# A change to a kernel

A Trainium2 kernel in raw Bass. Each change is traced through the code before it is run; then its result is given, and at the end why.

## The inputs

From the reference program:

~~~python
kernel_name = 'mk_early_fusion_d1_tok_img512_r4_7e329e'
~~~

The reference program's inputs, by name, type and shape:

~~~text
x: float32 [8, 1, 128, 128]
txt: float32 [8, 128, 128]
L0_tok_W1_w: float32 [128, 256]
L0_tok_W1_b: float32 [128]
L0_tok_W1_sw: float32 [128, 256]
L0_tok_W1_sb: float32 [128]
L0_tok_W2_w: float32 [128, 256]
L0_tok_W2_b: float32 [128]
L0_tok_W2_sw: float32 [128, 256]
L0_tok_W2_sb: float32 [128]
L0_tok_W3_w: float32 [128, 128]
L0_tok_W3_b: float32 [128]
L0_tok_eps_in1: float32 [256]
L0_tok_eps_out1: float32 [128]
L0_tok_eps_in2: float32 [256]
L0_tok_eps_out2: float32 [128]
L0_attn_Wq: float32 [128, 256]
L0_attn_bq: float32 [256]
L0_attn_Wk: float32 [128, 256]
L0_attn_bk: float32 [256]
L0_attn_Wv: float32 [128, 128]
L0_attn_bv: float32 [128]
L0_ffn_gate_w: float32 [8, 128]
L0_ffn_w1: float32 [8, 512, 128]
L0_ffn_w2: float32 [8, 128, 512]
L0_ffn_w3: float32 [8, 512, 128]
L0_ffn_sw1: float32 [512, 128]
L0_ffn_sw2: float32 [128, 512]
~~~

## The kernel

This version passes the check below. Parts that the changes do not touch are left out, as marked.

~~~python
import math
import numpy as np
import concourse.bass as bass
from concourse import mybir
from contextlib import ExitStack
B, IMG_SIDE, PATCH = 8, 128, 16
SIDE = IMG_SIDE // PATCH
N_IMG, N_TXT = SIDE * SIDE, 128
SEQ = N_IMG + N_TXT
D = 128
T = B * SEQ // 128
PAIRS = B // 2
TJ = 3
PT = TJ * 128
HEADS, DH = 8, 16
HS = 2 * HEADS
HSC = 8
LAM = 0.5
KC = PATCH * PATCH // 128
E, I = 8, 512
IC = I // 128
SLOT_TILES = (B * SEQ + E * 127) // 128
EPS = 1e-5
NPART = 3
Q_PARTS = (0, 1, 2, 0, 1, 0)
K_PARTS = (2, 1, 0, 1, 0, 0)
Q_COPIES = ((48, 0, 32), (80, 0, 16))
K_COPIES = ((48, 16, 32), (80, 32, 16))
SROWS = 16 * len(K_PARTS)
SHALF = SEQ - 128
# ... lines 31 to 33 left out
HB = XW + D
NSEP = 7
# ... lines 36 to 42 stand in the diff
    at, out = 0, {}
    for name, n in cols.items():
        out[name] = slice(at, at + n)
        at += n
    return out, at
def build_kernel(nc, xT, txt, wn, npack, rows, wpack, cpack, w13, w2, out):
    F32, BF16 = mybir.dt.float32, mybir.dt.bfloat16
    I32, U32 = mybir.dt.int32, mybir.dt.uint32
    ALU, ACT, AX = mybir.AluOpType, mybir.ActivationFunctionType, mybir.AxisListType
# ... lines 52 to 57 left out
    with ctx:
        def sb(name, shape, dt=F32):
            return ctx.enter_context(nc.sbuf_tensor(name, shape, dt))
        def sem(name):
            return ctx.enter_context(nc.semaphore(name))
        s_banks = ctx.enter_context(nc.psum_tensor("s_banks", [128, 4, 512], F32))
        bank = [s_banks[:, i, :] for i in range(4)] + [ctx.enter_context(nc.psum_tensor(f"bank{i}", [128, 512], F32)) for i in range(4, 8)]
        NST = 3
        SF = HS * PT // 2
# ... lines 67 to 80 left out
        def W(name):
            return wp_sb[:, WC[name]]
# ... lines 83 to 86 left out
        ident = C("ident")
# ... lines 88 to 90 left out
        wq_s = sb("wq_s", [128, 2 * D])
        hv = sb("hv", [128, T])
        wt = free_k[:, 2048:2304].rearrange("p (c n) -> p c n", c=KC)
        w1n = free_k[:, 2304:2560].rearrange("p (c n) -> p c n", c=KC)
# ... lines 95 to 102 stand in the diff
        gm = free_q[:, 1024:1536]
        ex = free_q[:, 1536:2048]
# ... lines 105 to 109 left out
        stats = sb("stats", [128, T, 6])
        mv = sb("mv", [128, T, 2])
        ve = sb("ve", [128, T])
        rstd = sb("rstd", [128, T])
        ln_u = sb("ln_u", [128, T])
        ln_b = sb("ln_b", [128, T])
        NF = 4
        NW = 3
        f_ring = sb("f_ring", [128, NF, PT])
        r1, r1v = sb("r1", [128, PT]), sb("r1v", [128, PT])
        parts = sb("parts", [128, NF, NPART, PT], BF16)
# ... lines 121 to 123 left out
        q_st, k_st = [[stacks[:, (2 * i + m) * 2 * SF:(2 * i + m + 1) * 2 * SF].rearrange("p (g t) -> p g t", g=HS) for i in range(NST)] for m in range(2)]
        vaug = sb("vaug", [128, T, HEADS, 32])
        smax = sb("smax", [128, 2, TJ, HS])
        mx_r = sb("mx_r", [128, TJ, HSC])
        mx_s = sb("mx_s", [128, 2, TJ, NPART, HSC], BF16)
# ... lines 129 to 135 stand in the diff
        o2 = sb("o2", [128, TJ * D])
        lg = sb("lg", [128, T, E])
# ... lines 138 to 181 left out
        assert spaces["stack"][1] <= 2 * SF and spaces["exp"][1] <= 2 * GH * 2 * SEQ
# ... lines 183 to 189 stand in the diff
        dve_step, pool_step = sem("dve_step"), sem("pool_step")
        diag_done, eo_mm = sem("diag_done"), sem("eo_mm")
        noisy = sem("noisy")
        tok_mm = sem("tok_mm")
        inner_done, mr_done, rec_done = sem("inner_done"), sem("mr_done"), sem("rec_done")
        ex_done = sem("ex_done")
        act_done = sem("act_done")
        h_mm = sem("h_mm")
        hn_ready, hn_act = sem("hn_ready"), sem("hn_act")
# ... lines 199 to 201 left out
        bq_done = sem("bq_done")
        misc_ready = sem("misc_ready")
        out_read = sem("out_read")
        f_done = sem("f_done")
        hi_done, mid_done = sem("hi_done"), sem("mid_done")
        split_done = [sem(f"split_done{i}") for i in range(NF)]
        part_ld = [[sem(f"part_ld{i}{c}") for c in range(2)] for i in range(NST)]
        stack_ld = [[sem(f"stack_ld{i}{c}") for c in range(2)] for i in range(NST)]
        max_ld = [[sem(f"max_ld{i}{c}") for c in range(2)] for i in range(NST)]
        init_done = sem("init_done")
        late_max = [sem(f"late_max{i}") for i in range(3)]
# ... lines 213 to 219 stand in the diff
        st_ready, exp_done = sem("st_ready"), sem("exp_done")
# ... lines 221 to 234 left out
        CASTS = 3
# ... lines 236 to 244 stand in the diff
            outs = [("out", p - 1, j) for j in range(TJ)] if p >= 1 else []
# ... lines 246 to 251 left out
        misc_no = {item: n for n, item in enumerate(misc_order)}
        SH_BANKS = (0, 2, 3, 4, 5)
        last_bank = 6 + misc_no[("hnT", 0, 3)] % 2
        SY_BANKS = (13 - last_bank, last_bank, 0)
        UP_BANKS, XT_BANK, Y_BANKS, RANK_BANK = ((2, 3), (4, 5)), 1, (6, 7), 1
# ... lines 257 to 272 stand in the diff
        ORDER = (0, 2, 1)
        def batches(j):
            return {0: [(0, 128, 0)], 1: [(0, SHALF, 0), (SHALF, 128 - SHALF, 1)], 2: [(0, 128, 1)]}[j]
        def copies(n):
            return n + 2
        def tok_bank(i, m):
# ... lines 279 to 292 stand in the diff
            h_txt = h[:, :, :].rearrange("p (a j) d -> p a j d", j=TJ)
            txt_v = txt.rearrange("(a j) n d -> n a j d", j=2)
            sp.dma_start(np_sb[:, :], npack).then_inc(ld_np, 16)
            sp.dma_start(c_sb[:, 0:256], cpack[:, 0:256]).then_inc(ld_id, 16)
            sp.dma_start(wn_sb, wn).then_inc(ld_wn, 16)
# ... lines 298 to 300 left out
            sp.dma_start(c_sb[:, 256:CN], cpack[:, 256:CN]).then_inc(ld_c, 16)
            sp.dma_start(wp_sb[:, :], wpack).then_inc(ld_wp, 16)
            sp.dma_start(rows_sb[:, :, :], rows.to_broadcast([128, 2, 128])).then_inc(ld_rows, 16)
            for j in range(2):
                sp.dma_start(h_txt[:, 1:PAIRS, 2 * j, :], txt_v[:, 1:PAIRS, j, :]).then_inc(ld_txt[1], 16)
# ... lines 306 to 326 stand in the diff
                for st, copies in ((q_st[b], Q_COPIES), (k_st[b], K_COPIES)):
                    for to, at, n in copies:
                        sp.dma_start(st[to:to + n, HSC * ch:HSC * (ch + 1), :], st[at:at + n, HSC * ch:HSC * (ch + 1), :]).then_inc(stack_ld[b][ch], 16)
# ... lines 330 to 351 stand in the diff
                gather_parts(p, 1)
                copy_blocks(p, 1)
                if p == 2:
                    sp.wait_ge(zero_done, 1)
                    sp.dma_start(hx_dram[0:1, :], empty[0:1, 0:XW]).then_inc(rows_st, 16)
# ... lines 357 to 375 left out
            for tc in range(3):
                sp.wait_ge(sh_add, tc + 1)
                sp.dma_start(hb_v[:, 4 * tc:4 * tc + 4, XW:HB], h[:, 4 * tc:4 * tc + 4, :]).then_inc(base_st, 16)
        @block.gpsimd
        def _(pool):
            steps = [0]
            def link(ins):
# ... lines 383 to 405 stand in the diff
                link(pool.tensor_tensor(r1[:, :], f, pr[:, 0, :], ALU.subtract))
                pool.tensor_scalar(pr[:, 1, :], r1[:, :], 1.0, 0.0, ALU.mult, ALU.add).then_inc(mid_done, 1)
                pool.wait_ge(mid_done, r - ACT_SPLITS + 1)
                pool.tensor_tensor(pr[:, 2, :], r1[:, :], pr[:, 1, :], ALU.subtract).then_inc(split_done[r % NF], 1)
                pool.wait_ge(split_done[r % NF], r // NF + 1)
# ... lines 411 to 419 left out
            link(pool.tensor_scalar(hnj[:, :, 0, D], hnj[:, :, 0, D], 1.0, float(N_IMG), ALU.mult, ALU.add))
            link(pool.tensor_scalar(hnj[0:N_IMG, :, 1, D], hnj[0:N_IMG, :, 1, D], 1.0, -float(N_TXT), ALU.mult, ALU.add))
# ... lines 422 to 449 stand in the diff
            def load_late_max(p, ch):
                pool.wait_ge(mx_evac, 2 * p + ch + 1)
                if p >= NST:
                    pool.wait_ge(st_ready, TJ * HEADS * (p - NST + 1))
# ... lines 454 to 489 left out
                pool.wait_ge(stored[i], 16 * len(range(i, SLOT_TILES, NY)))
# ... lines 491 to 505 stand in the diff
                act.wait_ge(lnb_done, k)
                for t in ts:
                    act.activation(hn[:, t, 0:D], h[:, t, :], ACT.Identity, bias=ln_b[:, t:t + 1], scale=rstd[:, t:t + 1]).then_inc(hn_act, 1)
            def copy_hnT(n):
                if n >= PAIRS:
                    act.wait_ge(misc_ready, misc_no[("hnT", 0, n - PAIRS)] + 1)
                else:
                    act.wait_ge(tr_done, copies(n))
                c = PT * (n % PAIRS)
                src = mbank(("hnT", 0, n - PAIRS)) if n >= PAIRS else bank[(5, 4)[n % 2]]
                act.activation(hnT[:, c:c + PT], src[:, 0:PT], ACT.Copy).then_inc(hnT_done, 1)
# ... lines 517 to 520 left out
            def copy_hnT0_img():
                act.wait_ge(tr_done, 2)
# ... lines 523 to 563 stand in the diff
                act.wait_ge(av_done, 3 * (half + 1))
                if half >= 2 and half % 2 == 0 and bb == 0:
# ... lines 566 to 610 stand in the diff
                for hd in range(HEADS):
# ... lines 612 to 660 left out
        def _(dve):
# ... lines 662 to 666 left out
            def step(ins):
                steps[0] += 1
                ins.then_inc(dve_step, 1)
                return steps[0]
            def rsqrt_steps(y, v, u):
                yield dve.tensor_scalar(y.bitcast(I32), v.bitcast(I32), -0.5, float(0x5F3759DF), ALU.mult, ALU.add)
                for _ in range(3):
                    yield dve.tensor_tensor(u, v, y, ALU.mult)
                    yield dve.scalar_tensor_tensor(u, u, -0.5, y, ALU.mult, ALU.mult)
                    yield dve.scalar_tensor_tensor(y, u, 1.5, y, ALU.add, ALU.mult)
# ... lines 677 to 699 left out
            def ln_bias(sl):
                dve.scalar_tensor_tensor(ln_b[:, sl], mv[:, sl, 0], -1.0, rstd[:, sl], ALU.mult, ALU.mult).then_inc(lnb_done, 1)
# ... lines 702 to 705 left out
            def norm_steps(sl):
                n = step(dve.tensor_scalar(ve[:, sl], mv[:, sl, 1], EPS, None, ALU.add))
                yield
                dve.wait_ge(dve_step, n)
                for ins in rsqrt_steps(rstd[:, sl], ve[:, sl], ln_u[:, sl]):
                    n = step(ins)
                    yield
                    dve.wait_ge(dve_step, n)
            for m, (bb, ss) in enumerate((("b1", "sb1"), ("b2", "sb2"))):
# ... lines 715 to 720 stand in the diff
                for kc in range(KC):
                    n = step(dve.scalar_tensor_tensor(wt[:, kc, :], bank[6][:, 128 * m:128 * (m + 1)], noise[:, 2 * m + kc:2 * m + kc + 1],
# ... lines 723 to 751 left out
            def image_tokens(i):
                a0, n = ((0, 1), (1, 1), (2, PAIRS - 2))[i]
                dve.wait_ge(h_mm, i + 1)
                pb = peb[:, :].rearrange("p (a d) -> p a d", a=1).to_broadcast([128, n, D])
                src = bank[5] if i == 2 else bank[4]
                at = D * (2 * i if i < 2 else 1)
                return step(dve.tensor_tensor(hj[:, a0:a0 + n, 1, :], src[:, at:at + n * D].rearrange("p (a d) -> p a d", a=n), pb, ALU.add))
            def take_v(p):
                item = ("proj", p, 4)
                dve.wait_ge(misc_ready, misc_no[item] + 1)
# ... lines 762 to 772 stand in the diff
                dve.wait_ge(s_ready, g + 1)
                if p >= 2 and g % (TJ * HEADS) == 0:
# ... lines 775 to 777 left out
            def split_steps(p, ch):
# ... lines 779 to 783 left out
                src = smax[:, p % 2, :, HSC * ch:HSC * (ch + 1)]
# ... lines 785 to 818 left out
                def wide(ap):
                    return ap.rearrange("p (t a) -> p t a", a=1).to_broadcast([128, n, E])
# ... lines 821 to 841 left out
            def ln_scale(t0, t1):
                ln_rstd(slice(t0, t1))
# ... lines 844 to 850 stand in the diff
            n = step(dve.tensor_tensor(peb[:, :], C("pe"), rows_sb[:, 0, :], ALU.add))
            next(norm_txt, None)
            dve.wait_ge(dve_step, n)
            def image_norm():
# ... lines 855 to 859 left out
                dve.wait_ge(dve_step, n)
                n = step(dve.bn_aggr(mv[:, 1, :], stats[:, 1, :]))
# ... lines 862 to 878 stand in the diff
            text = text_steps()
# ... lines 880 to 902 stand in the diff
                n = step(dve.scalar_tensor_tensor(inner[:, c], tok_bank(2, 0), bn_[:, 0:1], inner[:, c], ALU.add, ALU.mult))
                yield
                dve.wait_ge(dve_step, n)
# ... lines 906 to 949 stand in the diff
                        for i in range(TJ):
# ... lines 951 to 955 left out
                        if hd % 4 == 3:
                            splitting = split_steps(p + 1, hd // 4)
# ... lines 958 to 1057 left out
        def _(pe):
# ... lines 1059 to 1065 left out
            def gates(i, m):
                c = GROUPS[i]
                pe.wait_ge(ld_xr if i else ld_x, 16)
                pe.wait_ge(noisy, m + 2)
                for kc in range(KC):
                    ins = pe.matmul(tok_bank(i, m), (w1n, w2n)[m][:, kc, :], x_sb[:, kc, c], start=(kc == 0), stop=(kc == KC - 1))
                ins.then_inc(tok_mm, 1)
            def image_tokens(i):
                pe.wait_ge(act_done, i + 1)
                pe.wait_ge(ld_wp, 16)
                for a in ((0,), (1,), range(2, PAIRS))[i]:
                    dst = bank[5][:, D * (a - 1):D * a] if i == 2 else bank[4][:, 2 * D * a:2 * D * a + D]
                    ins = pe.matmul(dst, g_sb[:, 128 * a:128 * (a + 1)], W("w3"), start=True, stop=True)
                ins.then_inc(h_mm, 1)
            def transposes(n):
                if n == 1:
# ... lines 1082 to 1088 stand in the diff
                    pe.wait_ge(hnT_done, copies(n - 2))
                if n >= PAIRS:
                    wait_bank(("hnT", 0, n - PAIRS))
                dst = mbank(("hnT", 0, n - PAIRS)) if n >= PAIRS else bank[(5, 4)[n % 2]]
# ... lines 1093 to 1100 left out
            def transposes0_img():
                pe.wait_ge(hn_ready, 3)
# ... lines 1103 to 1121 stand in the diff
                n = misc_no[item]
                if n >= 2:
                    pe.wait_ge(*evacuated(misc_order[n - 2]))
            def proj(p, n):
                tok = slice(PT * p, PT * (p + 1))
                pe.wait_ge(hnT_done, copies(p))
                item = ("proj", p, n)
                wait_bank(item)
                if n < 4:
                    pe.matmul(mbank(item)[:, 0:PT], weight_of(n), hnT[:, tok], start=True, stop=True).then_inc(misc_ready, 1)
                    return
# ... lines 1133 to 1152 stand in the diff
            def score(p, hd, i):
                g = TJ * (HEADS * p + hd) + i
# ... lines 1155 to 1164 left out
            def max_rows(p, ch):
                item = ("max", p, ch)
                pe.wait_ge(cast_done, CASTS)
                pe.wait_ge(mx_split, 2 * p + ch + 1)
                wait_bank(item)
                for j in range(TJ):
                    ins = pe.matmul(mbank(item)[0:NPART * HSC, 128 * j:128 * (j + 1)], mx_s[:, ch, j, :, :].rearrange("p s g -> p (s g)"), ident_b[:, :],
                                    start=True, stop=True)
                ins.then_inc(misc_ready, 1)
            def score_t(p, hd, i):
                g = TJ * (HEADS * p + hd) + i
# ... lines 1176 to 1182 stand in the diff
                    pe.wait_ge(s_max, TJ * HEADS)
# ... lines 1184 to 1272 left out
            gates(0, 0)
            gates(0, 1)
# ... lines 1275 to 1320 stand in the diff
                for hd in range(HEADS):
# ... lines 1322 to 1452 left out
    npack = np.concatenate([n[k] for k in N_COLS], axis=1)
    rows = np.stack([g("tok_W3_b"), g("attn_bv")])[None]
# ... lines 1455 to 1481 left out
~~~

## The check

Each version is built for the chip and then run in the instruction-level simulator with its race detector on. The run must end, and the outputs must be finite and agree with the reference within bounds. A version can fail by a data race, a semaphore race, a deadlock, NaN or inf, wrong values, a read of memory that it has not written, or a refusal by the build. The simulator fills memory that was never written with NaN and refuses most reads of bytes that still belong to an earlier tile.

## Change 1, to the kernel above

~~~diff
--- before.py
+++ after.py
@@ -36,7 +36,7 @@
 T_EARLY = 6
 NO_TOKEN = 4096.0
 GROUPS = (slice(0, 2 * N_IMG), slice(2 * N_IMG, 4 * N_IMG), slice(4 * N_IMG, B * N_IMG))
-LN_FIRST, LN_TEXT, LN_LAST = (3, 4, 5), (6, 8, 9, 11), (7, 10)
+LN_FIRST, LN_REST = (3, 4, 5), (6, 7, 8, 9, 10, 11)
 MISH_TOP = (math.exp(20.0) + 2.0) * math.exp(20.0)
 N_COLS = dict(ei1=KC, ei2=KC, eo1=1, eo2=1, b1=1, sb1=1, b2=1, sb2=1, bq=2, bk=2)
 def columns(cols):
@@ -95,8 +95,8 @@
         w2n = free_k[:, 2560:2816].rearrange("p (c n) -> p c n", c=KC)
         bn_ = sb("bn_", [128, 2])
         bq4 = sb("bq4", [128, 2])
-        bqw4 = sb("bqw4", [128, 2, 2])
-        bw = sb("bw", [128, 2, 4])
+        bw, bqw4, bkw = [sb(n, [128, w]) for n, w in (("bw", 4), ("bqw4", 2), ("bkw", 4))]
+        rows_of = sb("rows_of", [128, 2])
         peb = sb("peb", [128, 128])
         g_sb = free_q[:, 0:512]
         inner = free_q[:, 512:1024]
@@ -129,7 +129,14 @@
         mx_p = sb("mx_p", [NPART * HSC, 2, PT], BF16)
         GH = TJ * HEADS // 2
         p_ring = sb("p_ring", [128, 2, GH, 2, SEQ])
-        qk_wide = p_ring[:, 0, :, :, :].rearrange("p g s q -> p (g s q)")[:, 0:2 * (HS // 4) * PT].rearrange("p (m u t) -> p m u t", m=2, u=HS // 4)
+        EARLY_Q = 2 * PT
+        EARLY_K = EARLY_Q + HS // 4 * PT
+        early = p_ring[:, 0, :, :, :].rearrange("p g s q -> p (g s q)")
+        q_rows = early[:, 0:EARLY_Q].rearrange("p (c t) -> p c t", c=2)
+        k_rows = early[:, EARLY_Q:EARLY_K].rearrange("p (u t) -> p u t", u=HS // 4)
+        wq_rows, wk_rows = [early[:, EARLY_K + 256 * m:EARLY_K + 256 * (m + 1)].rearrange("p (c n) -> p c n", c=2) for m in range(2)]
+        early_parts = p_ring[:, 1, :, :, :].rearrange("p g s q -> p (g s q)")[:, 0:4 * NPART * PT // 2].bitcast(BF16)\
+            .rearrange("p (n s t) -> p n s t", n=4, s=NPART)
         oT = sb("oT", [128, 2, 2, PT])
         rs = sb("rs", [128, TJ, HS])
         o1 = sb("o1", [128, TJ, HS, DH])
@@ -183,7 +190,7 @@
         ld_x, ld_xr, ld_wn, ld_rows, ld_wp, ld_c, ld_id, ld_np = [sem(f"ld_{n}") for n in ("x", "xr", "wn", "rows", "wp", "c", "id", "np")]
         ld_txt = [sem("ld_txt0"), sem("ld_txt1")]
         cast_done = sem("cast_done")
-        bw_zero, ld_bw = sem("bw_zero"), sem("ld_bw")
+        ld_bw, rows_done, w_rows_done = sem("ld_bw"), sem("rows_done"), sem("w_rows_done")
         wq_done = sem("wq_done")
         wide_done, rest_done, hi_act, mid_act = [sem(n) for n in ("wide_done", "rest_done", "hi_act", "mid_act")]
         w_ld, w_cp = sem("w_ld"), sem("w_cp")
@@ -213,7 +220,7 @@
         def max_loaded(p, ch):
             i = 2 * (p - 2) + ch - 1
             return (late_max[i], 16) if i >= 0 else (max_ld[p % NST][ch], 16)
-        ones_done = sem("ones_done")
+        ones_done, ones_late = sem("ones_done"), sem("ones_late")
         v_done = sem("v_done")
         s_ready, s_max = sem("s_ready"), sem("s_max")
         mx_evac, mx_split = sem("mx_evac"), sem("mx_split")
@@ -236,9 +243,8 @@
         STACK_DMAS = len(Q_COPIES) + len(K_COPIES)
         def proj_items(p):
             return [("proj", p, n) for n in range(5)]
-        WIDE = [("wide", u, m) for u in range(HS // 4) for m in range(2)]
-        ROWS0 = [("proj", 0, n) for n in range(5)]
-        misc_order = WIDE[0:2] + ROWS0[0:1] + WIDE[2:4] + ROWS0[1:4] + WIDE[4:6] + ROWS0[4:5] + proj_items(1)[0:2] + WIDE[6:8] + [("max", 0, 0)] + proj_items(1)[2:5]
+        ROWS0 = [("rows", c, m) for c in range(2) for m in range(2)]
+        misc_order = ROWS0[0:2] + proj_items(0)[0:2] + ROWS0[2:4] + proj_items(1)[0:2] + proj_items(0)[2:5] + proj_items(1)[2:4] + [("max", 0, 0), ("proj", 1, 4)]
         for p in range(PAIRS):
             ahead = proj_items(p + 2) if p + 2 < PAIRS else []
             misc_order += ahead[0:2] + [("max", p, 1)] + ahead[2:5]
@@ -257,16 +263,26 @@
         LAST_UP = [UP_BANKS[1][(SLOT_TILES - 1 + i) % 2] for i in range(2)]
         TURN_HEADS = (3, 4, 7)
         OUT_HEADS = (3, 3, 4)
+        TURNS0 = (0, 1, 4, 5, 2, 3, 6, 7)
+        ACT_SPLITS = len(TURNS0)
+        def turn(r):
+            return TURNS0.index(r) if r < ACT_SPLITS else r
+        def parts_of(r):
+            k = turn(r)
+            return early_parts[:, k - NF, :, :] if NF <= k < ACT_SPLITS else parts[:, k % NF, :, :]
+        def slot_sent(r):
+            was = TURNS0[r - ACT_SPLITS] if r < ACT_SPLITS + NF else r - NF
+            return part_ld[was // 4 % NST][was % 4 // 2], 16 * 2 * NPART * (was // 4 // NST + 1)
         def av_head(half):
             return 2 if half == 2 * PAIRS - 2 else 4 * (half % 2) + 3
         def mbank(item):
             return bank[6 + misc_no[item] % 2]
         def evacuated(item):
             kind, p, n = item
-            if kind == "wide":
-                return wide_done, 2 * p + n + 1
+            if kind == "rows":
+                return wide_done, 3 * p + (3 if n else 1)
             if kind == "proj":
-                return (f_done, 4 * p + n + 1) if n < 4 else (v_done, p + 1)
+                return (f_done, turn(4 * p + n) + 1) if n < 4 else (v_done, p + 1)
             if kind == "hnT":
                 return hnT_done, copies(PAIRS + n)
             return (mx_evac, 2 * p + n + 1) if kind == "max" else (out_read, TJ * p + n + 1)
@@ -279,14 +295,12 @@
             if i == 2:
                 return bank[5][:, 256 * m:256 * (m + 1)]
             return bank[2 * i + m][:, 0:128]
-        ACT_SPLITS = 8
         def hi_of(r):
-            return (hi_act, r + 1) if r < ACT_SPLITS else (hi_done, r - ACT_SPLITS + 1)
+            return (hi_act, turn(r) + 1) if r < ACT_SPLITS else (hi_done, r - ACT_SPLITS + 1)
         def mid_of(r):
-            return (mid_act, r + 1) if r < ACT_SPLITS else (mid_done, r - ACT_SPLITS + 1)
-        def pair0_tile(g):
-            u, i = divmod(g, 2 * TJ)
-            return u, 2 * u + i % 2, i // 2
+            return (mid_act, turn(r) + 1) if r < ACT_SPLITS else (mid_done, r - ACT_SPLITS + 1)
+        def low_of(r):
+            return split_done[turn(r) % NF], turn(r) // NF + 1
         block = ctx.enter_context(nc.Block())
         @block.sync
         def _(sp):
@@ -306,21 +320,19 @@
             def ones_rows(b):
                 v = k_st[b][SROWS:SROWS + NPART, :, :].rearrange("p g t -> p (g t)").rearrange("p (a c) -> p a c", c=128)
                 o = ones_b[SROWS:SROWS + NPART, :].rearrange("p (a c) -> p a c", a=1).to_broadcast([NPART, HS * PT // 128, 128])
-                sp.dma_start(v, o).then_inc(ones_done, 16)
+                sp.dma_start(v, o).then_inc(ones_done if b < 2 else ones_late, 16)
             def gather_parts(p, ch):
                 b = p % NST
                 if p >= NST:
                     sp.wait_ge(st_ready, TJ * HEADS * (p - NST + 1))
-                for m, st, order in ((0, q_st[b], Q_PARTS), (1, k_st[b], K_PARTS)):
+                todo = [(part, m) for m in range(2) for part in range(NPART)]
+                for part, m in sorted(todo) if p < 2 else todo:
+                    st, order = ((q_st[b], Q_PARTS), (k_st[b], K_PARTS))[m]
                     r = 4 * p + 2 * ch + m
-                    for part in range(NPART):
-                        j = order.index(part)
-                        if part < 2:
-                            sp.wait_ge(*(hi_of, mid_of)[part](r))
-                        else:
-                            sp.wait_ge(split_done[r % NF], r // NF + 1)
-                        sp.dma_start(st[16 * j:16 * (j + 1), HSC * ch:HSC * (ch + 1), :].rearrange("p g t -> p (g t)"),
-                                     parts[:, r % NF, part, :]).then_inc(part_ld[b][ch], 16)
+                    j = order.index(part)
+                    sp.wait_ge(*(hi_of, mid_of, low_of)[part](r))
+                    sp.dma_start(st[16 * j:16 * (j + 1), HSC * ch:HSC * (ch + 1), :].rearrange("p g t -> p (g t)"),
+                                 parts_of(r)[:, part, :]).then_inc(part_ld[b][ch], 16)
             def copy_blocks(p, ch):
                 b = p % NST
                 sp.wait_ge(part_ld[b][ch], 16 * 2 * NPART * (p // NST + 1))
@@ -330,22 +342,27 @@
             sp.wait_ge(cast_done, CASTS)
             ones_rows(0)
             ones_rows(1)
-            for ch in range(2):
-                gather_parts(0, ch)
-                copy_blocks(0, ch)
-            sp.wait_ge(h_mm, 3)
-            ones_rows(2)
             def load_max(p, ch):
                 sp.wait_ge(mx_evac, 2 * p + ch + 1)
                 if p >= NST:
                     sp.wait_ge(st_ready, TJ * HEADS * (p - NST + 1))
                 sp.dma_start(q_st[p % NST][SROWS:SROWS + NPART, HSC * ch:HSC * (ch + 1), :].rearrange("p g t -> p (g t)"), mx_p[:, ch, :])\
                     .then_inc(max_ld[p % NST][ch], 16)
-            for ch in range(2):
-                gather_parts(1, ch)
-                copy_blocks(1, ch)
+            gather_parts(0, 0)
+            gather_parts(1, 0)
+            copy_blocks(0, 0)
+            copy_blocks(1, 0)
+            gather_parts(0, 1)
+            load_max(0, 0)
+            gather_parts(1, 1)
+            copy_blocks(0, 1)
+            load_max(0, 1)
+            copy_blocks(1, 1)
+            sp.wait_ge(h_mm, 3)
+            ones_rows(2)
             for p in range(2, PAIRS):
-                load_max(p - 2, 1)
+                if p > 2:
+                    load_max(p - 2, 1)
                 gather_parts(p, 0)
                 copy_blocks(p, 0)
                 load_max(p - 1, 0)
@@ -383,23 +400,24 @@
                 steps[0] += 1
                 ins.then_inc(pool_step, 1)
                 pool.wait_ge(pool_step, steps[0])
-            pool.memset(bw[:, :, :], 0.0).then_inc(bw_zero, 1)
             pool.memset(vaug[:, :, :, DH + 1:32], 0.0).then_inc(init_done, 1)
             pool.memset(vaug[:, :, :, DH:DH + 1], 1.0).then_inc(init_done, 1)
             pool.memset(one8[:, :], 1.0).then_inc(init_done, 1)
             link(pool.memset(empty[:, :], 0.0))
             pool.memset(empty[:, D:XW], NO_TOKEN).then_inc(zero_done, 1)
             pool.wait_ge(zero_done, 1)
-            def rest(r):
-                pool.wait_ge(hi_act, r + 1)
-                pool.tensor_tensor(f_ring[:, r % NF, :], f_ring[:, r % NF, :], parts[:, r % NF, 0, :], ALU.subtract).then_inc(rest_done, 1)
-            def low(r):
-                pool.wait_ge(rest_done, r + 1)
-                pool.wait_ge(mid_act, r + 1)
-                pool.tensor_tensor(parts[:, r % NF, 2, :], f_ring[:, r % NF, :], parts[:, r % NF, 1, :], ALU.subtract).then_inc(split_done[r % NF], 1)
+            def rest(k):
+                f = f_ring[:, k % NF, :]
+                pool.wait_ge(hi_act, k + 1)
+                pool.tensor_tensor(f, f, parts_of(TURNS0[k])[:, 0, :], ALU.subtract).then_inc(rest_done, 1)
+            def low(k):
+                pr = parts_of(TURNS0[k])
+                pool.wait_ge(rest_done, k + 1)
+                pool.wait_ge(mid_act, k + 1)
+                pool.tensor_tensor(pr[:, 2, :], f_ring[:, k % NF, :], pr[:, 1, :], ALU.subtract).then_inc(split_done[k % NF], 1)
             def split(r):
                 pool.wait_ge(f_done, r + 1)
-                pool.wait_ge(part_ld[(r // 4 - 1) % NST][r % 4 // 2], 16 * 2 * NPART * ((r // 4 - 1) // NST + 1))
+                pool.wait_ge(*slot_sent(r))
                 f, pr = f_ring[:, r % NF, :], parts[:, r % NF, :, :]
                 pool.tensor_scalar(pr[:, 0, :], f, 1.0, 0.0, ALU.mult, ALU.add).then_inc(hi_done, 1)
                 pool.wait_ge(hi_done, r - ACT_SPLITS + 1)
@@ -422,28 +440,32 @@
             link(pool.tensor_scalar(vals[:, :, 1], C("token"), C("token")[:, 0:1], None, ALU.subtract))
             link(pool.tensor_tensor(vals[:, :, 0], C("token"), vals[:, :, 1], ALU.subtract))
             pool.tensor_scalar(vals[:, :, 0], vals[:, :, 0], 1.0, 1.0, ALU.mult, ALU.add).then_inc(ids_done, 1)
+            pool.wait_ge(ld_wp, 16)
+            for c in range(2):
+                for w, name, by in ((wq_rows, "wq", DH ** -0.5), (wk_rows, "wk", 1.0)):
+                    src = W(name)[:, 128 * c:128 * (c + 1)].rearrange("p (d l a) -> p a l d", l=2, a=4)
+                    dst = w[:, c, :].rearrange("p (a l d) -> p a l d", a=4, l=2)
+                    for l in range(2):
+                        pool.tensor_scalar(dst[:, :, l, :], src[:, :, l, :], by, 0.0, ALU.mult, ALU.add).then_inc(w_rows_done, 1)
             last = GROUPS[2]
-            for r in range(2):
-                rest(r)
-            low(0)
             pool.wait_ge(ex_done, 3)
             link(pool.tensor_scalar(gm[:, last], ex[:, last], 1.0, 2.0, ALU.mult, ALU.add))
             link(pool.tensor_tensor(mu[:, last], gm[:, last], ex[:, last], ALU.mult))
             link(pool.tensor_scalar(mu[:, last], mu[:, last], MISH_TOP, 0.0, ALU.min, ALU.add))
             pool.tensor_scalar(mr[:, last], mu[:, last], 1.0, 2.0, ALU.mult, ALU.add).then_inc(mr_done, 1)
-            for r in range(2, 4):
-                rest(r)
-                low(r - 1)
-            low(3)
+            for k in range(2):
+                rest(k)
+            for k in range(2):
+                low(k)
             pool.wait_ge(rec_done, 1)
             link(pool.tensor_tensor(mu[:, last], mu[:, last], ex[:, last], ALU.mult))
             pool.tensor_tensor(g_sb[:, last], mu[:, last], inner[:, last], ALU.mult).then_inc(act_done, 1)
             pool.wait_ge(act_done, 3)
-            rest(4)
-            for r in range(5, ACT_SPLITS):
-                rest(r)
-                low(r - 1)
-            low(ACT_SPLITS - 1)
+            for k in range(2, ACT_SPLITS, 2):
+                rest(k)
+                rest(k + 1)
+                low(k)
+                low(k + 1)
             pool.wait_ge(split_done[(ACT_SPLITS - 1) % NF], 2)
             for r in range(ACT_SPLITS, 4 * PAIRS):
                 split(r)
@@ -491,15 +513,16 @@
         @block.scalar
         def _(act):
             act.dma_start(x_sb[:, :, GROUPS[0]], xT[:, :, GROUPS[0]]).then_inc(ld_x, 16)
-            act.wait_ge(bw_zero, 1)
             at = NC_["bq"].start
-            biases = npack.rearrange("(d l a) n -> a d l n", l=2, a=4)
+            biases = npack.rearrange("(d l a) n -> a l d n", l=2, a=4)
             for a in range(4):
-                act.dma_start(bw[32 * a:32 * a + DH, :, :], biases[a][:, :, at:at + 4]).then_inc(ld_bw, 16)
-            def exp_gate(i):
+                act.dma_start(bw[32 * a:32 * (a + 1), :], biases[a][:, :, at:at + 4]).then_inc(ld_bw, 16)
+            def exp_half(i):
                 c = GROUPS[i]
-                act.wait_ge(tok_mm, 2 * i + 1 + (i == 2))
+                act.wait_ge(tok_mm, 2 * i + 1)
                 act.activation(ex[:, c], tok_bank(i, 0), ACT.Exp, bias=bn_[:, 0:1]).then_inc(ex_done, 1)
+            def inner_half(i):
+                c = GROUPS[i]
                 act.wait_ge(tok_mm, 2 * i + 2)
                 act.activation(inner[:, c], tok_bank(i, 1), ACT.Identity, bias=bn_[:, 1:2]).then_inc(inner_done, 1)
             def normalise(ts, k):
@@ -523,41 +546,41 @@
                 act.activation(hnT[:, 128:256], bank[4][:, 128:256], ACT.Copy).then_inc(hnT_done, 1)
             def bias_of(n):
                 return N("bk")[:, n // 2:n // 2 + 1] if n % 2 else bq4[:, n // 2:n // 2 + 1]
-            def evac_wide(u, m):
-                act.wait_ge(misc_ready, misc_no[("wide", u, m)] + 1)
-                bias = bw[:, u % 2, 2 + u // 2:3 + u // 2] if m else bqw4[:, u % 2, u // 2:u // 2 + 1]
-                act.activation(qk_wide[:, m, u, :], mbank(("wide", u, m))[:, 0:PT], ACT.Identity, bias=bias).then_inc(wide_done, 1)
-            def hi(r):
-                act.wait_ge(f_done, r + 1)
-                if r >= NF:
-                    act.wait_ge(part_ld[0][r % 4 // 2], 16 * 2 * NPART)
-                act.activation(parts[:, r % NF, 0, :], f_ring[:, r % NF, :], ACT.Copy).then_inc(hi_act, 1)
-            def mid(r):
-                act.wait_ge(rest_done, r + 1)
-                act.activation(parts[:, r % NF, 1, :], f_ring[:, r % NF, :], ACT.Copy).then_inc(mid_act, 1)
+            def evac_rows(c, m, l=0):
+                item = ("rows", c, m)
+                act.wait_ge(misc_ready, misc_no[item] + 1)
+                src = mbank(item)[:, 0:PT]
+                if m == 0:
+                    act.activation(q_rows[:, c, :], src, ACT.Identity, bias=bqw4[:, c:c + 1]).then_inc(wide_done, 1)
+                else:
+                    act.activation(k_rows[:, 2 * c + l, :], src, ACT.Identity, bias=bkw[:, 2 * c + l:2 * c + l + 1], scale=rows_of[:, l:l + 1]).then_inc(wide_done, 1)
+            def hi(k):
+                act.wait_ge(f_done, k + 1)
+                act.activation(parts_of(TURNS0[k])[:, 0, :], f_ring[:, k % NF, :], ACT.Copy).then_inc(hi_act, 1)
+            def mid(k):
+                act.wait_ge(rest_done, k + 1)
+                act.activation(parts_of(TURNS0[k])[:, 1, :], f_ring[:, k % NF, :], ACT.Copy).then_inc(mid_act, 1)
             def evac_proj(p, n):
-                r = 4 * p + n
+                k = turn(4 * p + n)
                 item = ("proj", p, n)
                 act.wait_ge(misc_ready, misc_no[item] + 1)
-                act.wait_ge(split_done[r % NF], r // NF)
-                act.activation(f_ring[:, r % NF, :], mbank(item)[:, 0:PT], ACT.Identity, bias=bias_of(n)).then_inc(f_done, 1)
+                act.wait_ge(split_done[k % NF], k // NF)
+                act.activation(f_ring[:, k % NF, :], mbank(item)[:, 0:PT], ACT.Identity, bias=bias_of(n)).then_inc(f_done, 1)
             def evac_max(p, ch):
                 item = ("max", p, ch)
                 act.wait_ge(misc_ready, misc_no[item] + 1)
                 if p >= 1:
                     act.wait_ge(*max_loaded(p - 1, ch))
                 act.activation(mx_p[:, ch, :], mbank(item)[0:NPART * HSC, 0:PT], ACT.Copy).then_inc(mx_evac, 1)
-                if p + ch >= 1:
-                    return
-                act.wait_ge(mx_evac, 2 * p + ch + 1)
-                act.dma_start(q_st[p % NST][SROWS:SROWS + NPART, HSC * ch:HSC * (ch + 1), :].rearrange("p g t -> p (g t)"), mx_p[:, ch, :])\
-                    .then_inc(max_ld[p % NST][ch], 16)
             def exp(p, hd, i):
                 g = TJ * (HEADS * p + hd) + i
                 act.wait_ge(st_ready, g + 1)
                 half = g // GH
                 if half >= 2:
                     act.wait_ge(av_done, 3 * (half - 1))
+                elif g == GH:
+                    for q in range(2):
+                        act.wait_ge(part_ld[q][1], 16 * 2 * NPART)
                 act.activation(p_ring[:, half % 2, TJ * (hd % 4) + ORDER[i], :, :], bank[2 + g % 2][:, 0:2 * SEQ].rearrange("p (s q) -> p s q", s=2),
                                ACT.Exp).then_inc(exp_done, 1)
             def evac_av(half, bb):
@@ -566,45 +589,46 @@
                     act.wait_ge(misc_ready, misc_no[("out", half // 2 - 1, TJ - 1)] + 1)
                 act.activation(oT[:, half % 2, :, SEQ * bb:SEQ * (bb + 1)],
                                bank[4 + bb][:, 0:2 * SEQ].rearrange("p (s q) -> p s q", s=2), ACT.Copy).then_inc(av_free[bb], 1)
-            exp_gate(0)
+            exp_half(0)
+            inner_half(0)
             act.wait_ge(ld_wp, 16)
             act.activation(wq_s[:, :], W("wq"), ACT.Copy, scale=DH ** -0.5).then_inc(wq_done, 1)
-            exp_gate(1)
+            exp_half(1)
+            inner_half(1)
+            exp_half(2)
             copy_hnT0_txt()
+            inner_half(2)
             copy_hnT0_img()
-            act.wait_ge(bq_done, 2)
-            def f_hi(r):
-                evac_proj(r // 4, r % 4)
-                hi(r)
-            evac_wide(0, 0)
-            evac_wide(0, 1)
+            act.wait_ge(bq_done, 3)
+            act.wait_ge(rows_done, 1)
+            def f_hi(k):
+                evac_proj(TURNS0[k] // 4, TURNS0[k] % 4)
+                hi(k)
+            evac_rows(0, 0)
+            evac_rows(0, 1, 0)
+            evac_rows(0, 1, 1)
             f_hi(0)
-            evac_wide(1, 0)
-            evac_wide(1, 1)
             f_hi(1)
             mid(0)
-            exp_gate(2)
+            evac_rows(1, 0)
+            mid(1)
+            evac_rows(1, 1, 0)
+            evac_rows(1, 1, 1)
+            copy_hnT(1)
             f_hi(2)
-            mid(1)
             f_hi(3)
             mid(2)
-            evac_wide(2, 0)
             mid(3)
-            evac_wide(2, 1)
-            copy_hnT(1)
             f_hi(4)
             f_hi(5)
             mid(4)
-            evac_wide(3, 0)
             mid(5)
-            evac_wide(3, 1)
-            evac_max(0, 0)
             f_hi(6)
             f_hi(7)
             mid(6)
             mid(7)
-            normalise(LN_TEXT, 1)
-            normalise(LN_LAST, 2)
+            evac_max(0, 0)
+            normalise(LN_REST, 1)
             copy_hnT(2)
             copy_hnT(3)
             for p in range(PAIRS):
@@ -715,6 +739,7 @@
                 ins = dve.scalar_tensor_tensor(bn_[:, m:m + 1], N(ss), noise[:, 4 + m:5 + m], N(bb), ALU.mult, ALU.add)
             ins.then_inc(noisy, 1)
             dve.tensor_scalar(bq4[:, :], N("bq"), DH ** -0.5, None, ALU.mult).then_inc(bq_done, 1)
+            dve.tensor_reduce(rows_of[:, :], ident.rearrange("p (a l d) -> p l a d", a=4, l=2), AX.XY, ALU.add).then_inc(rows_done, 1)
             dve.wait_ge(ld_wn, 16)
             dve.wait_ge(eo_mm, 1)
             def noisy_weights(m, wdst, beside=iter(())):
@@ -762,11 +787,10 @@
                 bv = rows_sb[:, 1:2, :].rearrange("p a (h d) -> p a h d", d=DH).to_broadcast([128, TJ, HEADS, DH])
                 dve.tensor_tensor(vaug[:, TJ * p:TJ * (p + 1), :, 0:DH], mbank(item)[:, 0:PT].rearrange("p (j h d) -> p j h d", j=TJ, d=DH),
                                   bv, ALU.add).then_inc(v_done, 1)
-            def row_max0(g):
-                u, hd, i = pair0_tile(g)
-                dve.wait_ge(s_ready, g + 1)
-                a = 2 * (g % 2)
-                dve.tensor_reduce(smax[:, 0, ORDER[i], 2 * hd:2 * hd + 2], s_banks[:, a:a + 2, 0:SEQ], AX.X, ALU.max, negate=True).then_inc(s_max, 1)
+            def row_max0(k):
+                u, i = divmod(k, TJ)
+                dve.wait_ge(s_ready, 2 * (k + 1))
+                dve.tensor_reduce(smax[:, 0, ORDER[i], 4 * u:4 * u + 4], s_banks[:, :, 0:SEQ], AX.X, ALU.max, negate=True).then_inc(s_max, 2)
             def row_max(p, hd, i):
                 g = TJ * (HEADS * p + hd) + i
                 j = ORDER[i]
@@ -844,7 +868,10 @@
                 ln_apply(range(t0, t1))
             mish(0, norm_txt)
             dve.wait_ge(ld_bw, 16 * 4)
-            dve.tensor_scalar(bqw4[:, :, :], bw[:, :, 0:2], DH ** -0.5, None, ALU.mult).then_inc(bq_done, 1)
+            dve.wait_ge(rows_done, 1)
+            dve.tensor_scalar(bqw4[:, :], bw[:, 0:2], DH ** -0.5, None, ALU.mult).then_inc(bq_done, 1)
+            dve.tensor_tensor(bkw[:, :].rearrange("p (c l) -> p c l", c=2), bw[:, 2:4].rearrange("p (c l) -> p c l", l=1).to_broadcast([128, 2, 2]),
+                              rows_of[:, :].rearrange("p (c l) -> p c l", c=1).to_broadcast([128, 2, 2]), ALU.mult).then_inc(bq_done, 1)
             next(norm_txt, None)
             dve.wait_ge(ld_rows, 16)
             dve.wait_ge(ld_c, 16)
@@ -862,17 +889,16 @@
                 yield
                 dve.wait_ge(dve_step, n)
                 yield from norm_steps(slice(1, 2))
-            TEXT = (3, 5) + LN_TEXT
             def text_steps():
                 yield from norm_txt
                 for t in (0, 2):
                     yield ln_apply((t,))
-                dve.wait_ge(ld_txt[1], 32)
-                for t in TEXT:
+            def stats_steps(ts):
+                for t in ts:
                     n = step(dve.bn_stats(stats[:, t, :], h[:, t, :]))
                     yield
                 dve.wait_ge(dve_step, n)
-                for t in TEXT:
+                for t in ts:
                     n = step(dve.bn_aggr(mv[:, t, :], stats[:, t, :]))
                     yield
                 dve.wait_ge(dve_step, n)
@@ -880,23 +906,20 @@
             for _ in image_norm():
                 next(text, None)
             ln_apply((1,))
-            mish(1, text)
             for _ in text:
+                pass
+            mish(1)
+            dve.wait_ge(ld_txt[1], 32)
+            for _ in stats_steps((3, 5)):
                 pass
             def pair1_norm():
                 n = image_tokens(1)
                 yield
                 dve.wait_ge(dve_step, n)
-                n = step(dve.bn_stats(stats[:, 4, :], h[:, 4, :]))
-                yield
-                dve.wait_ge(dve_step, n)
-                n = step(dve.bn_aggr(mv[:, 4, :], stats[:, 4, :]))
-                yield
-                dve.wait_ge(dve_step, n)
-                yield from norm_steps(slice(TJ, T))
+                yield from stats_steps((4,))
+                yield from norm_steps(slice(TJ, 2 * TJ))
                 for t in LN_FIRST:
                     yield ln_apply((t,))
-                yield ln_bias(slice(TJ, T))
             def last_factor():
                 c = GROUPS[2]
                 dve.wait_ge(inner_done, 3)
@@ -906,44 +929,37 @@
                 dve.wait_ge(mr_done, 1)
                 yield dve.reciprocal(ex[:, c], mr[:, c]).then_inc(rec_done, 1)
             def last_norm_steps():
-                sl = slice(7, 11, 3)
                 n = image_tokens(2)
                 yield
                 dve.wait_ge(dve_step, n)
-                for t in LN_LAST:
-                    n = step(dve.bn_stats(stats[:, t, :], h[:, t, :]))
-                yield
-                dve.wait_ge(dve_step, n)
-                for t in LN_LAST:
-                    n = step(dve.bn_aggr(mv[:, t, :], stats[:, t, :]))
-                yield
-                dve.wait_ge(dve_step, n)
-                n = step(dve.tensor_scalar(ve[:, sl], mv[:, sl, 1], EPS, None, ALU.add))
-                yield
-                dve.wait_ge(dve_step, n)
-                for ins in rsqrt_steps(rstd[:, sl], ve[:, sl], ln_u[:, sl]):
-                    n = step(ins)
-                    yield
-                    dve.wait_ge(dve_step, n)
-                yield ln_bias(sl)
-            splitting, pair1, last_mish, last_norm = iter(()), pair1_norm(), last_factor(), last_norm_steps()
-            for a in range(TJ * HEADS):
-                row_max0(a)
-                for _ in range(3):
-                    next(pair1, None)
-                if a in (4, 7):
-                    next(last_mish)
-                if a == 9:
+                yield from stats_steps((7, 10))
+                yield from norm_steps(slice(2 * TJ, T))
+                yield ln_bias(slice(2 * TJ, T))
+            for _ in pair1_norm():
+                pass
+            splitting, last_mish, rest_text, last_norm = iter(()), last_factor(), stats_steps((6, 8, 9, 11)), last_norm_steps()
+            for k in range(TJ * HEADS // 2):
+                row_max0(k)
+                if k == 0:
+                    for _ in last_mish:
+                        pass
+                for _ in range(4 if 1 <= k <= 2 else 0):
+                    next(rest_text, None)
+                if k == 3:
+                    for _ in rest_text:
+                        pass
+                if k == 6:
                     take_v(0)
-                if a == TJ * HEADS - 2:
-                    take_v(1)
-                next(splitting, None)
-                for _ in range((a >= GH + 2) + (a >= GH + 3)):
+                for _ in range(2):
+                    next(splitting, None)
+                for _ in range((0, 0, 0, 0, 5, 4, 0, 2, 3, 4, 4, 0)[k]):
                     next(last_norm, None)
-                if (a + 1) % GH == 0:
-                    splitting = split_steps(0, a // GH)
+                if k == GH // 2 - 1:
+                    splitting = split_steps(0, 0)
             for _ in last_norm:
                 pass
+            take_v(1)
+            splitting = split_steps(0, 1)
             for p in range(PAIRS):
                 for hd in range(HEADS):
                     if p + 1 < PAIRS:
@@ -1082,7 +1098,7 @@
                     pe.wait_ge(hn_ready, 2 * TJ)
                     pe.wait_ge(hnT_done, 2)
                 elif n < PAIRS:
-                    pe.wait_ge(hn_act, len(LN_TEXT) + n - 1)
+                    pe.wait_ge(hn_act, TJ * (n - 1))
                 else:
                     pe.wait_ge(hn_ready, TJ * (n - PAIRS + 3))
                 if n == 3:
@@ -1103,19 +1119,16 @@
                 pe.transpose(bank[4][:, 128:256], hn[:, 1, 0:D], ident).then_inc(tr_done, 1)
             def weight_of(n):
                 return (W("wk") if n % 2 else wq_s)[:, 128 * (n // 2):128 * (n // 2) + 128]
-            def wide(u, m, tiles=range(TJ)):
-                item = ("wide", u, m)
+            def rows(c, m, tiles=range(TJ)):
+                item = ("rows", c, m)
                 if tiles[0] == 0:
                     wait_bank(item)
                 pe.wait_ge(hnT_done, 2 if 1 in tiles else 1)
-                pe.wait_ge(wq_done, 1)
-                w = (W("wk") if m else wq_s[:, :]).rearrange("p (c d g) -> p c d g", c=2, d=DH)
+                pe.wait_ge(w_rows_done, 8)
                 dst = mbank(item)[:, 0:PT].rearrange("p (j t) -> p j t", j=TJ)
                 src = hnT[:, 0:PT].rearrange("p (j t) -> p j t", j=TJ)
                 t = slice(tiles[0], tiles[-1] + 1, tiles[-1] - tiles[0] if len(tiles) == 2 else 1)
-                for a in range(4):
-                    slot = 4 * u + a
-                    ins = pe.matmul(dst[32 * a:32 * a + DH, t, :], w[:, slot // HSC, :, slot % HSC], src[:, t, :], start=True, stop=True)
+                ins = pe.matmul(dst[:, t, :], (wk_rows if m else wq_rows)[:, c, :], src[:, t, :], start=True, stop=True)
                 if 1 in tiles:
                     ins.then_inc(misc_ready, 1)
             def wait_bank(item):
@@ -1133,20 +1146,19 @@
                 for j in range(TJ):
                     ins = pe.matmul(mbank(item)[:, 128 * j:128 * (j + 1)], hnT[:, PT * p + 128 * j:PT * p + 128 * (j + 1)], W("wv"), start=True, stop=True)
                 ins.then_inc(misc_ready, 1)
-            def score0(g):
-                u, hd, i = pair0_tile(g)
+            def score0(k):
+                u, i = divmod(k, TJ)
                 j = ORDER[i]
-                if g < 2:
-                    pe.wait_ge(act_done, g + 1)
+                if k == 0:
+                    pe.wait_ge(act_done, 2)
                 else:
-                    pe.wait_ge(s_max, g - 1)
-                pe.wait_ge(wide_done, 2 * u + 2)
-                for s in range(2):
-                    a = 32 * (2 * (g % 2) + s)
-                    for r0, rn, bb in batches(j):
-                        ins = pe.matmul(bank[2 * (g % 2) + s][r0:r0 + rn, 0:SEQ], qk_wide[a:a + DH, 0, u, 128 * j + r0:128 * j + r0 + rn],
-                                        qk_wide[a:a + DH, 1, u, SEQ * bb:SEQ * (bb + 1)], start=True, stop=True, tile_position=(a, r0))
-                ins.then_inc(s_ready, 1)
+                    pe.wait_ge(s_max, 2 * k)
+                pe.wait_ge(wide_done, 3 * (u // 2) + u % 2 + 2)
+                for r0, rn, bb in batches(j):
+                    for a in range(4):
+                        ins = pe.matmul(bank[a][r0:r0 + rn, 0:SEQ], q_rows[32 * a:32 * (a + 1), u // 2, 128 * j + r0:128 * j + r0 + rn],
+                                        k_rows[32 * a:32 * (a + 1), u, SEQ * bb:SEQ * (bb + 1)], start=True, stop=True, tile_position=(32 * a, r0))
+                ins.then_inc(s_ready, 2)
             def stacked(p, ch):
                 pe.wait_ge(part_ld[p % NST][ch], 16 * 2 * NPART * (p // NST + 1))
                 pe.wait_ge(stack_ld[p % NST][ch], 16 * STACK_DMAS * (p // NST + 1))
@@ -1176,7 +1188,8 @@
                 j = ORDER[i]
                 if g % GH == 0:
                     pe.wait_ge(*max_loaded(p, hd // 4))
-                    pe.wait_ge(ones_done, 16 * NST)
+                    pe.wait_ge(ones_done, 16 * 2)
+                    pe.wait_ge(ones_late, 16 if p >= 2 else 0)
                 if p == 0 and g % GH == 0:
                     stacked(0, hd // 4)
                 if g == 0:
@@ -1275,46 +1288,39 @@
             gates(1, 0)
             gates(1, 1)
             image_tokens(0)
+            gates(2, 0)
             transposes0_txt()
-            wide(0, 0, (0, 2))
+            gates(2, 1)
             transposes0_img()
-            wide(0, 1, (0, 2))
-            wide(0, 0, (1,))
-            wide(0, 1, (1,))
+            rows(0, 0, (0, 2))
+            rows(0, 1, (0, 2))
+            rows(0, 0, (1,))
+            rows(0, 1, (1,))
             image_tokens(1)
             proj(0, 0)
-            for k in range(TJ * HEADS // 2):
-                score0(2 * k)
-                score0(2 * k + 1)
-                if k == 0:
-                    wide(1, 0)
-                    wide(1, 1)
-                elif k == 1:
-                    proj(0, 1)
-                    gates(2, 0)
+            score0(0)
+            proj(0, 1)
+            rows(1, 0)
+            rows(1, 1)
+            transposes(1)
+            proj(1, 0)
+            for k in range(1, TJ * HEADS // 2):
+                score0(k)
+                if k == 1:
+                    proj(1, 1)
                 elif k == 2:
-                    gates(2, 1)
                     proj(0, 2)
                 elif k == 3:
+                    image_tokens(2)
                     proj(0, 3)
-                    wide(2, 0)
                 elif k == 4:
-                    wide(2, 1)
                     proj(0, 4)
-                elif k == 5:
-                    transposes(1)
-                    proj(1, 0)
-                elif k == 6:
-                    proj(1, 1)
-                    wide(3, 0)
+                elif k in (5, 6):
+                    proj(1, k - 3)
                 elif k == 7:
-                    wide(3, 1)
-                    image_tokens(2)
+                    max_rows(0, 0)
                 elif k == 8:
-                    max_rows(0, 0)
-                    proj(1, 2)
-                elif k < 11:
-                    proj(1, k - 6)
+                    proj(1, 4)
             transposes(2)
             transposes(3)
             for p in range(PAIRS):
~~~

### Trace

1. Hunks in order.
- The LN groups become `LN_FIRST` and `LN_REST`.
- `bw`, `bqw4`, `bkw` and `rows_of` are reshaped or new.
- `p_ring[:, 0]` holds `q_rows`, `k_rows`, `wq_rows`, `wk_rows`; `p_ring[:, 1]` holds `early_parts`.
- Semaphores `rows_done`, `w_rows_done`, `ones_late` are added and `bw_zero` is removed.
- `misc_order` (banks 6 and 7) is reordered, and `TURNS0`, `parts_of`, `slot_sent`, `low_of` are new.
- SP gathers, copies and max loads are reordered.
- Pool builds row weights and reorders `rest`/`low`.
- ACT splits `exp_gate` into `exp_half` and `inner_half`, with changed waits on `tok_mm`.
- DVE row maxima take four banks at once, and the norms are regrouped.
- PE moves `gates(2, *)` early (bank 5), replaces `wide` by `rows`, and `score0` fills banks 0-3.

2. Space in `p_ring`. One half is 12·2·192 = 4608 floats. `EARLY_Q` = 768, `EARLY_K` = 768 + 4·384 = 2304, and the two weight blocks end at 2816. `early_parts` takes 4·3·384/2 = 2304 floats. Both fit.

3. Do the row weights match the old slots? The old slot 8c+g used column 128c + 8d + g. The new view `(d l a)` gives column 8d + 4l + a, so g = 4l + a, stored at row 32a + 16l + d. `rows_of` sums `ident` over a and d, giving 1 where the partition's l matches. `k_rows[:, 2c+l]` is scaled by that mask and its bias `bkw` is masked too. The 32-row contraction therefore keeps only one l. The `ident` load wait on DVE stands, if anywhere, in lines left out. Values agree.

4. The `bw` DMA has destination [32,4] and source [2,16,4], 128 elements each, in order l, d, n. The kernel already sends [128,384] into [16,3072]. All 32 partitions of each group are written, so the removed zero fill is not missed.

5. Does `misc_order` equal PE's issue order? The list is rows00, rows01, p00, p01, rows10, rows11, p10, p11, p02, p03, p04, p12, p13, max00, p14. PE issues exactly that, from `rows(0, 0, (0, 2))` to `proj(1, 4)` at k=8. `wide_done` targets for rows are 1, 3, 4, 6, and ACT increments in that order. The length goes from 19 to 15, so later bank parity is kept.

6. Split slots. k=0..3 carry r=0,1,4,5 in `parts`; k=4..7 carry r=2,3,6,7 in `early_parts`. `slot_sent(8)` waits on `part_ld[0][0]` ≥ 96, and `slot_sent(10)` (was=4) on `part_ld[1][0]` ≥ 96. For r=12, was=8, giving `part_ld[2][0]` ≥ 96. `f_ring` slot 0 at k=4 waits on `split_done[0]` ≥ 1, which `low(0)` gives. These counts close.

7. Does `exp` overwrite early data? At g=0 `score_t` waits on `s_max` ≥ 24, and twelve increments of 2 reach 24 after all `score0` reads. At g=12 ACT waits on `part_ld[0][1]` and `part_ld[1][1]` ≥ 96, which covers the gathers of r=2,3,6,7. Closed by the two new waits.

8. Deadlock. `rows(1, 0)` needs f_done 1. `proj(1, 0)` needs wide_done 4, which follows `mid(0)`. That needs Pool `rest(0)`, which follows `ex_done` 3, and `ex_done` 3 comes from `exp_half(2)` ahead of the hnT0 copies. `image_tokens(2)` at k=3 needs act_done 3, whose reciprocal DVE issues at k=0. `max_rows(0, 0)` at k=7 needs the split steps started after k=5. `hn_act` targets 3 and 6 match six `normalise` activations. No cycle is visible in the printed lines.

9. Scores. `score0(0)` waits on act_done 2, so banks 0-3 no longer hold gates. Each `score0(k)` waits on `s_max` ≥ 2k and each reduction on `s_ready` ≥ 2(k+1), so PE and DVE alternate on all four banks. Ordered.

10. Bank 5 and group 2. `tok_bank(2, m)` is `bank[5][:, 256 * m:256 * (m + 1)]`, so both gates share bank 5 over all 128 partitions. Previously ACT waited on `tok_mm` for `2 * i + 1 + (i == 2)`, which is 6 for i=2: both gates finished before the Exp read. Now `exp_half(2)` waits on `2 * i + 1` = 5, which is reached when `gates(2, 0)` completes. PE then runs `transposes0_txt()` and `gates(2, 1)`, which writes bank 5 columns 256-511. Does anything hold PE until the Exp has read columns 0-255?

11. `gates` waits only on `ld_xr` 16 and `noisy` 3, both met early. The body of `transposes0_txt` is left out, but the diff does not touch it. In the old order it preceded `gates(2, 0)`, hence the third Exp, so it cannot contain a wait on `ex_done` 3 without hanging the passing kernel. The normalised text tiles it needs come from DVE after `mish(0)`, and no printed line in that path depends on the third Exp. On ACT, `exp_half(2)` sits behind `inner_half(1)`, so its time floats against PE.

12. The Exp read of bank 5 and the matmul write of bank 5 are therefore unordered, in the same quadrants. The Trainium skill's PSUM page says that two engines on one bank and quadrant at once raise a collision even at disjoint columns, and that guarding must be by bank and not by address. The split of `exp_gate` dropped the only guard. `inner_half(2)` waits on `tok_mm` 6, which is after the write, so only the Exp is exposed.

13. Is the rest of bank 5 ordered? `image_tokens(2)` waits on act_done 3, which follows `inner_done` 3 and DVE's read of `tok_bank(2, 0)`. Which bank `transposes0_txt` writes is in lines left out.

14. Weighing: layouts, counts and slot reuse close. The unclosed place is `exp_half(2)` reading bank 5 against `gates(2, 1)` writing it, with the removed `+ (i == 2)` as the lost order. The forecast is a race reported as a PSUM bank conflict, early in the run.

Verdict before the run: it fails with a data race (chance of passing: 24 in 100).

### Result

The version failed with a data race.

~~~text
PsumBankConflict: PSUM bank conflict (core 0): PE WRITE(bank5) and the earlier Activation READ(bank5) both use PSUM bank 5, partitions 0-31, and nothing orders them: the earlier instruction is Activation instruction #11 and engine PE is only synchronized with Activation instructions through #7.
Prior Instruction I-664 : ACT Activation wait:S[tok_mm]>=5 out=[dt.float32@stacks_set+14080:[[18432, 128], [1, 256]]] in=[dt.float32@bank5_set:[[512, 128], [1, 256]], dt.float32@bn__set:[[2, 128], [1, 1]], 1, 0] func=ActivationFunctionType.Exp  update:S[ex_done]++1
Current Instruction I-2559 :  PE Matmult wait:S[noisy]>=3 out=[dt.float32@bank5_set+256:[[512, 128], [1, 256]]] in=[dt.float32@stacks_set+15616:[[18432, 128], [1, 256]], dt.float32@stacks_set+17920:[[18432, 128], [1, 128]]] start_tensor_calc=True stop_tensor_calc=False tile_size=(128, 128) tile_position=(0, 0) 
~~~

## Trying a fix

Steps 10 to 12 found this. The message's Activation #11 waits for `tok_mm` 5 and reads `bank5`; the PE matmul at `bank5` + 256 waits only for `noisy` 3. A repair must hold `gates(2, 1)` until `ex_done` is 3, which keeps the Exp early.

~~~diff
--- before.py
+++ after.py
@@ -1291,4 +1291,5 @@
             gates(2, 0)
             transposes0_txt()
+            pe.wait_ge(ex_done, 3)
             gates(2, 1)
             transposes0_img()
~~~

The third Exp completes before PE writes the second gate, and `inner_half(2)` already waits for `tok_mm` 6. The Exp needs only the fifth token matmul and earlier ACT work, so the new wait closes no cycle. A later fault may have been hidden: `max_rows(0, 0)` waits for split steps of which DVE has taken four by k=7, and their number rests on left-out lines. A pass is more likely than not. Chance of passing: 73 in 100.

The patched version passed the check.

The run confirms that `pe.wait_ge(ex_done, 3)` orders the reported pair, and the check found no second fault behind it; the patched version was not run on a chip. It cures the fault and gives up overlap of `gates(2, 1)` with the third Exp. Two words in the cause are false. "Only": the matmul also follows `pe.wait_ge(ld_xr if i else ld_x, 16)`. "Must": `exp_half(2)` waiting for `tok_mm` 6 would also order the pair.

## Why change 1 failed

The deciding rule is the one on the Trainium skill's PSUM page: order accesses of two engines by bank and quadrant, not by address, since disjoint columns still collide. Before the change the ACT wait `2 * i + 1 + (i == 2)` protected these lines, holding the third Exp until both gates had written.

The page measures a TensorE write against a ScalarE read raising `PSUM_COLLISION` and spoiling data, so a run on the chip would meet that error if the two overlap in time. That overlap was not run.

The trace in hindsight. The forecast before the first run was right. Steps 10 to 12 decided it, and they hold.

Step 11 rested on the unprinted body of `transposes0_txt`, but argued it soundly from the old order: a wait there on the third Exp would have hung the passing kernel. The message's "through #7" agrees with it.

The patched version keeps every other line of the change. Its pass therefore settles, for the simulator, step 3's `ident` load, the ordering around the unprinted bank in step 13, the counts of steps 5 to 9, and the worry of the fix's forecast over the split steps that `max_rows(0, 0)` waits for.

To carry over. When a wait is lowered, split or moved so that one engine touches a PSUM bank earlier, check that no other engine can access the same bank and quadrants meanwhile, in whatever columns. A wait on either side of the pair can give the order.
